# A change to a kernel

A Trainium2 kernel in raw Bass. Each change is traced through the code before it is run; then its result is given, and at the end why.

## The inputs

From the reference program:

~~~python
kernel_name = 'mk_conv_seq_d4_conv_nchw512_r4_7381de'
~~~

The reference program's inputs, by name, type and shape:

~~~text
x: float32 [16, 128, 16, 16]
L0_conv_w1: float32 [16, 256]
L0_conv_b1: float32 [16]
L0_conv_w2: float32 [128, 16]
L0_conv_b2: float32 [128]
L1_conv_reduce_w: float32 [64, 128]
L1_conv_reduce_b: float32 [64]
L1_conv_dw_w: float32 [64, 1, 3, 3]
L1_conv_dw_b: float32 [64]
L1_conv_bn_gamma: float32 [64]
L1_conv_bn_beta: float32 [64]
L1_conv_bn_mean: float32 [64]
L1_conv_bn_var: float32 [64]
L1_conv_gate_w1: float32 [8, 64]
L1_conv_gate_b1: float32 [8]
L1_conv_gate_w2: float32 [64, 8]
L1_conv_gate_b2: float32 [64]
L1_conv_temperature: float32 [8, 1, 1]
L1_conv_post_w: float32 [128, 128]
L1_conv_post_b: float32 [128]
L2_conv_gamma: float32 [128]
L2_conv_beta: float32 [128]
L2_conv_w_qkv: float32 [384, 128]
L2_conv_b_qkv: float32 [384]
L2_conv_w_proj: float32 [128, 128]
L2_conv_b_proj: float32 [128]
L3_conv_Wq: float32 [128, 128, 3, 3]
L3_conv_Wk: float32 [128, 128, 3, 3]
L3_conv_Wv: float32 [128, 128, 3, 3]
L3_conv_Wc: float32 [128, 128, 3, 3]
L3_conv_gamma: float32 [128]
L3_conv_beta: float32 [128]
~~~

## The kernel

This version passes the check below. Parts that the changes do not touch are left out, as marked.

~~~python
from contextlib import ExitStack
import numpy as np
import concourse.bass as bass
from concourse import mybir
N, C, H, W = 16, 128, 16, 16
HW = H * W
PAIRS = N // 2
PX = 2 * HW
P = 128
CH = HW // P
HID0 = 2 * C // 16
MID = C // 2
HID1 = MID // 8
HEADS = 8
DH = C // HEADS
SLOT = 32
QUADS = HEADS * SLOT // P
TAPS = 9
PW = W + 2
MIXES = 4
KH = 3
KC = KH * C
WC = MIXES * KC
POS = (2, 0, 1, 3)
HT = W // 2
GC = C // 32
GPX = P // N
BATCH = 4
BATCHES = HW // GPX // BATCH
L2_SCALE = DH ** -0.5
L3_SCALE = float(1.0 / np.sqrt(np.float32(C)))
FAR = -1e30
STAGE = {1: 0, 3: 1, 4: 2, 5: 3, 6: 4, 7: 5, 9: 6, 10: 7, 11: 8, 13: 9, 14: 10, 15: 11, 16: 12, 17: 13, 18: 14,
         20: 15, 21: 16}
STAGES = 17
SLOTS = 3 * HEADS
UNITS = 6
GROUPS = 6
UNITS_IN = [0, 0, 0, 0, 2, 2, 2, 3, 3, 2, 2, 2, 2, 2, 2, 1, 3, 2, 2, 1, 1, 1, 1, 0]
FIRST_OUT = {6: 0, 11: 1, 17: 2}
SECOND_OUT = {8: 0, 14: 1, 22: 2}
LN_GROUPS = (slice(0, 2), slice(2, N))
UNITS_V = (2, 2, 2, 2, 2, 2)
UNITS_END = (1, 2, 3, 3)
LAG = 2
OUT_SLOT = 2 * HEADS + LAG
F32 = mybir.dt.float32
F32R = mybir.dt.float32r
ALU = mybir.AluOpType
ACT = mybir.ActivationFunctionType
X = mybir.AxisListType.X
XY = mybir.AxisListType.XY
SMALL = [("ident", P), ("lo_rows", 1), ("hi_rows", 1), ("one_row", 1), ("sign_b", 1),
         ("w1x", HID0), ("w1o", HID0), ("w2", C), ("b1", 1), ("b2", 1),
         ("reduce_w", MID), ("reduce_b", 1), ("dw", TAPS), ("dw_b", 1), ("bn_gamma", 1), ("bn_beta", 1),
         ("bn_mean", 1), ("bn_var", 1), ("gb1", 1), ("gb2", 1), ("bq", QUADS), ("bv", 1), ("bproj", 1),
         ("wproj", C),
         ("gw1", 2 * HID1), ("gw2", P), ("fwd", CH * 2 * P), ("mask1", P), ("mask3", P), ("group", P),
         ("mean_all", P), ("inv_aa", HW), ("inv_bb", HW), ("inv_ab", HW), ("even_a", HW), ("even_b", HW),
         ("temp", 1), ("post1", C), ("post2", C), ("post_b", 1), ("combine", 2 * SLOT),
         ("gn_gamma", 1), ("gn_beta", 1), ("wq", QUADS * P), ("wk", QUADS * P),
         ("bk", QUADS), ("wv", C), ("ln_gamma", 1), ("ln_beta", 1)]
AT, _o = {}, 0
for _n, _w in SMALL:
    AT[_n] = (_o, _o + _w)
    _o += _w
SMALL_W = _o
FIRST_W = AT["gw1"][0]
def program(nc, x, small, convs, out):
    with ExitStack() as ctx:
        def sb(name, shape, dt=F32):
            return ctx.enter_context(nc.sbuf_tensor(name, shape, dt))
        def sem(name):
            return ctx.enter_context(nc.semaphore(name))
        cst = sb("cst", [P, SMALL_W])
        def c(name, rows=P, r0=0):
            a, b = AT[name]
            return cst[r0:r0 + rows, a:b]
        w_stage = sb("w_stage", [P, TAPS * C])
        w_hi = sb("w_hi", [P, 3, WC], F32R)
# ... lines 81 to 85 left out
        bn_tmp = sb("bn_tmp", [P, 2])
        bq_lo = sb("bq_lo", [P, QUADS])
        proj_bias = sb("proj_bias", [P, 1])
        pow_half = sb("pow_half", [P, N])
# ... lines 90 to 146 left out
        xn = sb("xn", [P, 2, HW])
        qk = sb("qk", [P, 4, QUADS, PX], F32R)
        q_hm = qk[:, 0, :, :]
        q_hl = qk[:, 1, :, :]
        k_hi = qk[:, 2, :, :]
        k_lo = qk[:, 3, :, :]
        v_t = sb("v_t", [P, 2, CH, HEADS // 2, 6 * SLOT], F32R)
        nmax2 = sb("nmax2", [P, 2, CH, QUADS, P])
        q_max = sb("q_max", [P, QUADS, HW], F32R)
        prob = sb("prob", [P, 2, CH, HW])
        p_hi = sb("p_hi", [P, 3, CH, HW], F32R)
        p_lo = sb("p_lo", [P, 3, CH, HW], F32R)
        den2 = sb("den2", [P, CH, HEADS])
        o2 = sb("o2", [P, 2 * QUADS, HW])
        h_t = sb("h_t", [P, CH, C])
        x2_res = sb("x2_res", [P, 2, HW])
        h_c = sb("h_c", [P, 2, HW])
        x3_pair = sb("x3_pair", [P, 2, HW])
        windows = sb("windows", [P, MIXES, H, HT])
        win_0 = sb("win_0", [P, 2, MIXES, 2, H + 2, HT], F32R)
# ... lines 167 to 191 left out
        partial3 = [o2[:, n, :] for n in range(2)]
        y = qkv3[2]
        sum3 = sb("sum3", [P, 2, 2, N])
        tm3 = sb("tm3", [P, N])
        tmv3 = sb("tmv3", [P, 2, N])
        var3 = sb("var3", [P, N])
        rstd3 = sb("rstd3", [P, N])
        la = sb("la", [P, N])
        lma = sb("lma", [P, N])
        lb = sb("lb", [P, N])
        bank = [ctx.enter_context(nc.psum_tensor(f"bank{n}", [P, 512], F32)) for n in range(8)]
        FRONT = (0, 1)
        S_BANK = 2
        ST_BANK = (3, 4)
        O_BANK = (5, 6)
        H_BANK = (S_BANK, FRONT[1])
        CONV = 7
        def s_bank(n):
            if n < HEADS:
                return O_BANK[n % 2]
            return O_BANK[1] if n < HEADS + HEADS // 2 + LAG and n % 2 else S_BANK
        def s_before(n):
            return max([k + 1 for k in range(n) if s_bank(k) == s_bank(n)], default=0)
        cst_loaded, cst2_loaded, x_loaded = sem("cst_loaded"), sem("cst2_loaded"), sem("x_loaded")
        wst_loaded = sem("wst_loaded")
        w_mixed, w_halved, w_split_hi, w_split = sem("w_mixed"), sem("w_halved"), sem("w_split_hi"), sem("w_split")
        pool_set, vec_set, vec_pre, bias_mm = sem("pool_set"), sem("vec_set"), sem("vec_pre"), sem("bias_mm")
        bn_pow = sem("bn_pow")
        xt_done, xt_copied, energy_done, e_min_done = sem("xt_done"), sem("xt_copied"), sem("energy_done"), sem("e_min_done")
        att0_exp, att0_inv_done, att0t_done, att0t_copied = sem("att0_exp"), sem("att0_inv_done"), sem("att0t_done"), sem("att0t_copied")
        o0_done, o0_scaled, diff0_done, sum_x_done = sem("o0_done"), sem("o0_scaled"), sem("diff0_done"), sem("sum_x_done")
        hid0_done, hid0_relu, z0_done, z0_exp = sem("hid0_done"), sem("hid0_relu"), sem("z0_done"), sem("z0_exp")
        z0_chain, x1_done = sem("z0_chain"), sem("x1_done")
# ... lines 225 to 236 left out
        s_done, s_max, maxt_done, maxt_copied = sem("s_done"), sem("s_max"), sem("maxt_done"), sem("maxt_copied")
        st_done, st_exp, pv_done, den_done, h_scaled = sem("st_done"), sem("st_exp"), sem("pv_done"), sem("den_done"), sem("h_scaled")
        o2_copied, ot_done, x2_res_done = sem("o2_copied"), sem("ot_done"), sem("x2_res_done")
        ht_done, ht_copied, proj_done, x3_done = sem("ht_done"), sem("ht_copied"), sem("proj_done"), sem("x3_done")
        x3_kept = sem("x3_kept")
        win_done, win_high, win_low = sem("win_done"), sem("win_high"), sem("win_low")
        group_done, first_copied, first_summed = sem("group_done"), sem("first_copied"), sem("first_summed")
# ... lines 244 to 252 left out
        def tiled(t):
            return t[:, :].rearrange("p (t n x) -> p n t x", n=N, x=GPX)
        def batch(b):
            return slice(b * BATCH * P, (b + 1) * BATCH * P)
        def v_views(m):
            v_m = v_t[:, m, :, :, :].rearrange("p k t (a e z) -> p (k t) a e z", a=3, e=2)
            return (bank[S_BANK][:, m * HW:(m + 1) * HW].rearrange("p (n a d) -> p n a d", a=2, d=DH),
                    v_m[:, :, 0:3:2, 0, 0:DH], v_m[:, :, 0:3:2, 1, 0:DH])
        def conv_bank(j, g):
            return ST_BANK[0] if isinstance(j, int) and j == PAIRS - 1 and g % 2 else CONV
        def make_windows(dve, src, dst):
            even, odd = src[:, :, :, 0:W:2], src[:, :, :, 1:W:2]
            dve.tensor_scalar(dst[:, 0, :, :, 0:1], odd[:, :, :, 0:1], -1.0, None, ALU.mult)
            dve.tensor_tensor(dst[:, 0, :, :, 1:HT], odd[:, :, :, 0:HT - 1], odd[:, :, :, 1:HT], ALU.subtract)
            dve.tensor_tensor(dst[:, 1, :, :, :], even, odd, ALU.add)
            dve.tensor_tensor(dst[:, 2, :, :, :], odd, even, ALU.subtract)
            dve.tensor_copy(dst[:, 3, :, :, HT - 1:HT], even[:, :, :, HT - 1:HT])
            return dve.tensor_tensor(dst[:, 3, :, :, 0:HT - 1], even[:, :, :, 0:HT - 1], even[:, :, :, 1:HT],
                                     ALU.subtract)
        def halves(t):
            return t[:, :, :].rearrange("p m (e k) -> p m e k", e=2)
        def after(eng, s, value):
            if not (isinstance(value, int) and value <= 0):
                eng.wait_ge(s, value)
        x_d = x.rearrange("n c h w -> c n (h w)")
# ... lines 278 to 280 left out
        def _(sp):
# ... lines 282 to 284 left out
            def load_weights(k):
                if k:
                    sp.wait_ge(w_split, k)
                sp.dma_start(w_stage[:, :], convs[:, k * 3 * KC:(k + 1) * 3 * KC]).then_inc(wst_loaded, 16)
            def load_x(i):
                sp.wait_ge(xt_done, i)
                sp.wait_ge(o0_done, i)
                sp.wait_ge(sum_x_done, i)
                sp.wait_ge(diff0_done, i)
                sp.dma_start(x_in[:, :, :], x_d[:, bass.ds(2 * i, 2), :]).then_inc(x_loaded, 16)
            def store_x3(j):
                sp.wait_ge(x3_done, 2 * j + 2)
                sp.dma_start(out_d[:, bass.ds(2 * j, 2), :], x3_pair[:, :, :]).then_inc(x3_kept, 16)
            load_weights(0)
            load_weights(1)
# ... lines 300 to 317 left out
        def _(pool):
# ... lines 319 to 326 left out
            def mix_weights(k):
                g = [w_stage[:, x * KC:(x + 1) * KC] for x in range(3)]
                u1, u2 = w_mix[:, 0:KC], w_mix[:, KC:2 * KC]
                pool.wait_ge(wst_loaded, 16 * (k + 1))
                pool.tensor_tensor(u1, g[0], g[2], ALU.add).then_inc(w_mixed, 1)
                pool.wait_ge(w_mixed, 3 * k + 1)
                pool.tensor_tensor(u2, u1, g[1], ALU.subtract).then_inc(w_mixed, 1)
                pool.wait_ge(w_mixed, 3 * k + 2)
                pool.tensor_tensor(u1, u1, g[1], ALU.add).then_inc(w_mixed, 1)
            def weights_low(k, hi, lo):
                pool.wait_ge(w_split_hi, 2 * k + 2)
                pool.tensor_tensor(lo[:, 0:2 * KC], w_mix, hi[:, 0:2 * KC].bitcast(F32), ALU.subtract)
                for x in range(2):
                    o = (2 + x) * KC
                    ins = pool.tensor_tensor(lo[:, o:o + KC], w_stage[:, 2 * x * KC:(2 * x + 1) * KC],
                                             hi[:, o:o + KC].bitcast(F32), ALU.subtract)
                ins.then_inc(w_split, 1)
            def stage(k, i):
                if k == 3:
                    pool.wait_ge(o0_scaled, 2 * i + 2)
                    pool.wait_ge(x_loaded, 16 * i + 16)
                    pool.tensor_tensor(diff0[:, :, :], x_in[:, :, :], o0[:, :, :], ALU.subtract).then_inc(diff0_done, 1)
                if k == 8:
                    pool.wait_ge(n2m_done, i + 1)
                    pool.tensor_tensor(rn[:, :], n2m[:, :], pow_half[:, 0:1], ALU.pow).then_inc(rn_done, 1)
                if k == 11:
                    pool.wait_ge(ab_copied, i + 1)
                    pool.tensor_tensor(b_signed[:, :], ab[:, 1, :], c("sign_b").to_broadcast([P, P]),
                                       ALU.mult).then_inc(b_signed_done, 1)
                    pool.tensor_tensor(ab_sq[:, :, :], ab[:, :, :], ab[:, :, :], ALU.mult).then_inc(squares_done, 1)
                    pool.tensor_tensor(a_times_b[:, :], ab[:, 0, :], ab[:, 1, :], ALU.mult).then_inc(squares_done, 1)
                if k == 16:
                    pool.wait_ge(gvar_done, i + 1)
                    pool.tensor_tensor(grstd[:, :], gvar[:, :], pow_half[:, 0:2], ALU.pow).then_inc(grstd_done, 1)
            def residual(i):
                pool.wait_ge(x2_done, 2 * i + 2)
                after(pool, x3_done, 2 * i)
                pool.tensor_tensor(x2_res[:, :, :].rearrange("p m x -> p (m x)"),
                                   x2[:, :, :].rearrange("p m x -> p (m x)"),
                                   proj_bias[:, :].to_broadcast([P, PX]), ALU.add).then_inc(x2_res_done, 1)
            def window_low(j, m):
                pool.wait_ge(win_high, 2 * j + m + 1)
                pool.tensor_tensor(win_lo[0][:, :, m, 1:H + 1, :], windows[:, :, :, :],
                                   win_hi[0][:, :, m, 1:H + 1, :].bitcast(F32), ALU.subtract).then_inc(win_low, 1)
            def first_sum(j, w):
                pool.wait_ge(first_copied, 3 * j + w + 1)
                pool.tensor_tensor(first[:, 0, :], first[:, 0, :], first[:, 1, :], ALU.add).then_inc(first_summed, 1)
            def prob_low(j, n):
                pool.wait_ge(st_exp, 2 * HEADS * j + n + 1)
                if n >= 3:
                    pool.wait_ge(pv_done, 2 * HEADS * j + n - 2)
                pool.tensor_tensor(p_lo[:, n % 3, :, :], prob[:, n % 2, :, :], p_hi[:, n % 3, :, :].bitcast(F32),
                                   ALU.subtract).then_inc(p_split, 1)
# ... lines 380 to 432 left out
            def low_half(i, s, h):
                pool.wait_ge(last_high, 4 * i + 2 * s + h + 1)
                for m in range(2):
                    ins = pool.tensor_tensor(win_lo[s][:, 2 * h:2 * h + 2, m, 1:H + 1, :],
                                             windows3[s][:, 2 * h:2 * h + 2, m, :, :],
                                             win_hi[s][:, 2 * h:2 * h + 2, m, 1:H + 1, :].bitcast(F32), ALU.subtract)
                ins.then_inc(last_low, 1)
# ... lines 440 to 444 left out
        def _(act):
            def split_weights(k, hi):
                act.wait_ge(w_mixed, 3 * k + 3)
                act.activation(w_mix, w_mix, ACT.Copy, scale=0.5).then_inc(w_halved, 1)
                act.activation(hi[:, 2 * KC:].rearrange("p (x c) -> p x c", x=2),
                               w_stage[:, :].rearrange("p (x c) -> p x c", x=3)[:, 0:3:2, :],
                               ACT.Copy).then_inc(w_split_hi, 1)
                act.wait_ge(w_halved, k + 1)
                act.activation(hi[:, 0:2 * KC], w_mix, ACT.Copy).then_inc(w_split_hi, 1)
            def values(i):
                act.wait_ge(v_done, i + 1)
                for m in range(2):
                    v, v_h, v_l = v_views(m)
                    act.activation(v_h, v, ACT.Copy).then_inc(v_high, 1)
            def ones_rows(i):
                for q in range(QUADS):
                    act.wait_ge(qk_low, 4 * i + QUADS + q + 1)
                    act.activation(k_lo[:, q, :], k_lo[:, q, :].bitcast(F32), ACT.Identity, scale=c("hi_rows"),
                                   bias=c("one_row")).then_inc(k_rows, 1)
            def window_high(j, m):
                after(act, group_done, GROUPS * j)
                act.wait_ge(win_done, 2 * j + m + 1)
                act.activation(win_hi[0][:, :, m, 1:H + 1, :], windows[:, :, :, :], ACT.Copy).then_inc(win_high, 1)
            def first_copy(j, w):
                act.wait_ge(group_done, GROUPS * j + 2 * w + 1)
                if w:
                    act.wait_ge(joined, 3 * j + w)
                act.activation(first[:, :, :].rearrange("p a x -> p (a x)"), bank[conv_bank(j, 2 * w)][:, :],
                               ACT.Copy).then_inc(first_copied, 1)
            def stage(k, i):
                if k == 0:
                    act.wait_ge(xt_done, i + 1)
                    act.activation(xh_ab[:, :], bank[0][:, :], ACT.Copy).then_inc(xt_copied, 1)
                    act.wait_ge(x_loaded, 16 * i + 16)
                    for m in range(2):
                        ins = act.activation((filt, even)[m][:, :], x_in[:, m, :], ACT.Copy, accum_out=sum_x[:, m:m + 1])
                    ins.then_inc(sum_x_done, 1)
                if k == 1:
                    act.wait_ge(e_min_done, i + 1)
                    for m in range(2):
                        act.activation(att0[:, m, :], bank[1][:, m * C:(m + 1) * C], ACT.Exp, bias=e_min[:, m:m + 1],
                                       scale=-1.0, accum_out=att0_sum[:, m:m + 1]).then_inc(att0_exp, 1)
                if k == 2:
                    act.wait_ge(att0t_done, i + 1)
                    act.activation(att0_t[:, :, :], bank[0][:, 0:2 * C], ACT.Copy).then_inc(att0t_copied, 1)
                if k == 3:
                    act.wait_ge(o0_done, i + 1)
                    act.wait_ge(att0_inv_done, i + 1)
                    after(act, x1_done, 2 * i)
                    for m in range(2):
                        act.activation(o0[:, m, :], bank[1][:, m * HW:(m + 1) * HW], ACT.Identity,
                                       scale=att0_inv[:, m:m + 1], accum_out=sum_o0[:, m:m + 1]).then_inc(o0_scaled, 1)
                if k == 4:
                    act.wait_ge(hid0_done, i + 1)
                    act.activation(hid0[:, :], bank[0][0:HID0, 0:2], ACT.Relu, bias=c("b1", HID0),
                                   scale=1.0 / HW).then_inc(hid0_relu, 1)
                if k == 5:
                    act.wait_ge(z0_done, i + 1)
                    act.activation(z0[:, :], bank[1][:, 0:2], ACT.Exp, bias=neg_b2[:, :], scale=-1.0).then_inc(z0_exp, 1)
                if k == 6:
                    act.wait_ge(red_done, i + 1)
                    act.activation(red[:, 1:H + 1, 1:W + 1], bank[0][:, 0:HW].rearrange("p (h w) -> p h w", w=W),
                                   ACT.Identity, bias=c("reduce_b")).then_inc(red_copied, 1)
                if k == 8:
                    act.wait_ge(dw_tap, TAPS * i + TAPS)
                    act.activation(xr[:, :], even[:, :], ACT.Relu, bias=bn_shift[:, :],
                                   scale=bn_scale[:, :], accum_out=sum_xr[:, :]).then_inc(xr_done, 1)
                    act.wait_ge(xr_done, i + 1)
                    act.activation(sq_junk[:, :], xr[:, :], ACT.Square, accum_out=n2[:, :]).then_inc(n2_done, 1)
                if k == 9:
                    act.wait_ge(hid1_done, i + 1)
                    act.activation(hid1[:, :], bank[1][0:2 * HID1, 0:1], ACT.Relu, bias=c("gb1", 2 * HID1),
                                   scale=1.0 / HW).then_inc(hid1_relu, 1)
                if k == 10:
                    act.wait_ge(z1_done, i + 1)
                    act.activation(z1[:, :], bank[0][:, 0:1], ACT.Exp, bias=neg_gb2[:, :], scale=-1.0).then_inc(z1_exp, 1)
                if k == 11:
                    act.wait_ge(dft_done, i + 1)
                    act.activation(ab[:, :, :], bank[0][:, 0:2 * P], ACT.Copy).then_inc(ab_copied, 1)
                if k == 12:
                    act.wait_ge(even_done, i + 1)
                    act.activation(even[:, :], bank[0][:, 0:HW], ACT.Copy).then_inc(even_copied, 1)
                    act.wait_ge(nmax1_done, i + 1)
                    act.activation(att1[:, :], logit1[:, :], ACT.Exp, bias=nmax1[:, :],
                                   accum_out=att1_sum[:, :]).then_inc(att1_exp, 1)
                if k == 13:
                    act.wait_ge(filt_done, i + 1)
                    act.wait_ge(z1_chain, 3 * i + 3)
                    act.activation(filt[:, :], bank[1][:, 0:HW], ACT.Identity, scale=fscale[:, :]).then_inc(filt_scaled, 1)
            def o2_copy(j, m, half):
                act.wait_ge(pv_done, 2 * HEADS * j + HEADS * m + HEADS // 2 * (half + 1))
                after(act, ot_done, 2 * j + m)
                act.activation(o2[:, QUADS * half:QUADS * (half + 1), :].rearrange("p q x -> p (q x)"),
                               bank[O_BANK[half]][:, :], ACT.Copy).then_inc(o2_copied, 1)
            def h_copy(j, m):
                act.wait_ge(ht_done, 2 * j + m + 1)
                act.activation(h_c[:, m, :], bank[H_BANK[m]][:, 0:HW], ACT.Copy).then_inc(ht_copied, 1)
            def qk_high_parts(i, what):
                for q in range(QUADS):
                    if what == "q":
                        act.wait_ge(qk_done, 4 * i + q + 1)
                        act.activation(q_hm[:, q, :], bank[FRONT[q]][:, :], ACT.Identity, bias=bq_lo[:, q:q + 1],
                                       scale=c("lo_rows")).then_inc(qk_high, 1)
                    else:
                        act.wait_ge(qk_done, 4 * i + QUADS + q + 1)
                        act.activation(k_hi[:, q, :], bank[ST_BANK[q]][:, :], ACT.Identity,
                                       bias=c("bk")[:, q:q + 1]).then_inc(qk_high, 1)
            def slots(j, i=None, cj=None):
                for s in range(SLOTS):
                    n = s - HEADS
                    before = not (isinstance(j, int) and j == 0)
                    if s == 1 and before:
                        h_copy(j - 1, 1)
                    if s == 2:
                        values(j)
                    if s == 4:
                        ones_rows(j)
                    if s == 3 and before:
                        window_high(j - 1, 1)
                    if s == 2 and cj is None:
                        split_weights(2, w_hi[:, 2, :])
                    if n >= 0:
                        scores = bank[ST_BANK[n % 2]][:, :]
                        act.wait_ge(st_done, 2 * HEADS * j + n + 1)
                        if n >= 3:
                            act.wait_ge(pv_done, 2 * HEADS * j + n - 2)
                        act.activation(p_hi[:, n % 3, :, :], scores, ACT.Exp, scale=L2_SCALE)
                        if n >= 2:
                            act.wait_ge(p_split, 2 * HEADS * j + n - 1)
                        act.activation(prob[:, n % 2, :, :], scores, ACT.Exp, scale=L2_SCALE).then_inc(st_exp, 1)
                    if n == HEADS // 2 + LAG - 1 or n == HEADS + HEADS // 2 + LAG - 1:
                        o2_copy(j, n // HEADS, 0)
                    if n == HEADS + LAG - 1:
                        o2_copy(j, 0, 1)
                    if s == OUT_SLOT + 1:
                        h_copy(j, 0)
                    if s in FIRST_OUT and cj is not None and not (i is None and FIRST_OUT[s] == 2):
                        first_copy(cj, FIRST_OUT[s])
                    if s in STAGE and i is not None:
                        stage(STAGE[s], i)
                if i is not None:
                    qk_high_parts(i, "q")
                o2_copy(j, 1, 1)
                if i is not None:
                    qk_high_parts(i, "k")
                    window_high(j, 0)
                else:
                    first_copy(cj, 2)
            act.wait_ge(vec_set, 5)
# ... lines 594 to 612 left out
            for b in range(BATCHES + 2):
# ... lines 614 to 624 left out
                if a >= 0:
                    act.wait_ge(att3t_done, a + 1)
                    act.activation(att3_t[:, batch(a)], bank[4 + a % 2][:, :], ACT.Copy).then_inc(att3t_copied, 1)
            for b in range(BATCHES + 1):
                if b < BATCHES:
                    act.wait_ge(v3t_done, b + 1)
                    if b >= 2:
                        act.wait_ge(virt_done, b - 1)
                    act.activation(v3_t[:, b % 2, :, :], bank[2 + b % 2][:, :], ACT.Copy).then_inc(v3t_copied, 1)
                a = b - 1
                if a >= 0:
                    act.wait_ge(virt_done, a + 1)
                    if a >= 2:
                        act.wait_ge(sum3_done, 2 * (a - 1))
                    act.activation(virt[:, batch(a)], bank[6 + a % 2][:, :], ACT.Copy).then_inc(virt_copied, 1)
                    act.activation(sq3[a % 2], bank[6 + a % 2][:, :], ACT.Square).then_inc(sq3_done, 1)
                if b == 3:
# ... lines 642 to 665 left out
        def _(dve):
# ... lines 667 to 678 left out
            dve.wait_ge(bias_mm, 1)
            dve.tensor_tensor(proj_bias[:, :], bank[CONV][:, 0:1], c("bproj"), ALU.add).then_inc(vec_set, 1)
            dve.wait_ge(vec_set, 6)
            dve.wait_ge(pool_set, 7)
            def stage(k, i):
# ... lines 684 to 743 left out
                if k == 15:
                    dve.wait_ge(y1_done, i + 1)
                    dve.wait_ge(x1_done, 2 * i + 2)
                    after(dve, x2_res_done, i)
                    for m in range(2):
                        dve.scalar_tensor_tensor(x2[:, m, :], bank[m][:, 0:HW], c("post_b"), x1[:, m, :],
# ... lines 750 to 759 left out
                if k == 16:
# ... lines 761 to 775 left out
                    for m in range(2):
                        dve.tensor_scalar(xn[:, m, :], x2[:, m, :], ga[:, m:m + 1], gb[:, m:m + 1], ALU.mult,
                                          ALU.add).then_inc(xn_done, 1)
            def qk_low_parts(i, what):
                for q in range(QUADS):
                    if what == "q":
                        dve.wait_ge(qk_high, 4 * i + q + 1)
                        dve.scalar_tensor_tensor(q_hl[:, q, :], bank[FRONT[q]][:, :], c("bq")[:, q:q + 1],
                                                 q_hm[:, q, :].bitcast(F32), ALU.add, ALU.subtract).then_inc(qk_low, 1)
                    else:
                        dve.wait_ge(qk_high, 4 * i + QUADS + q + 1)
                        dve.scalar_tensor_tensor(k_lo[:, q, :], bank[ST_BANK[q]][:, :], c("bk")[:, q:q + 1],
                                                 k_hi[:, q, :].bitcast(F32), ALU.add, ALU.subtract).then_inc(qk_low, 1)
            def values(i):
                for m in range(2):
                    v, v_h, v_l = v_views(m)
                    dve.wait_ge(v_high, 2 * i + m + 1)
                    dve.tensor_tensor(v_l, v, v_h.bitcast(F32), ALU.subtract).then_inc(v_copied, 1)
            def join_max(j, m):
                dve.wait_ge(maxt_done, 2 * j + m + 1)
                if m:
                    dve.wait_ge(st_done, 2 * HEADS * j + HEADS)
                dve.scalar_tensor_tensor(q_max[:, :, :], q_hl[:, :, m * HW:(m + 1) * HW].bitcast(F32), c("hi_rows"),
                                         bank[ST_BANK[1]][:, :].rearrange("p (q x) -> p q x", q=QUADS),
                                         ALU.mult, ALU.add).then_inc(maxt_copied, 1)
            def row_max(j, n):
                m, h = n // HEADS, n % HEADS
                dve.wait_ge(s_done, 2 * HEADS * j + n + 1)
                col = SLOT * (h % 4) + DH
                dve.tensor_reduce(nmax2[:, m, :, h // 4, col:col + 1],
                                  bank[s_bank(n)][:, :].rearrange("p (k s) -> p k s", k=CH), X, ALU.max,
                                  negate=True).then_inc(s_max, 1)
            def normalise(j, m):
                out_h = bank[S_BANK][:, :].rearrange("p (n w) -> p n w", w=SLOT)
                dve.wait_ge(ot_done, 2 * j + m + 1)
                dve.reciprocal(den2[:, :, :].rearrange("p k h -> p (k h)"), out_h[:, :, DH]).then_inc(den_done, 1)
                dve.wait_ge(den_done, 2 * j + m + 1)
                dve.tensor_tensor(h_t[:, :, :].rearrange("p k (h d) -> p (k h) d", d=DH), out_h[:, :, 0:DH],
                                  den2[:, :, :].rearrange("p k h -> p (k h)").unsqueeze(2)
                                  .to_broadcast([P, CH * HEADS, DH]), ALU.mult).then_inc(h_scaled, 1)
            def add_x2(j, m):
                dve.wait_ge(proj_done, 2 * j + m + 1)
                dve.wait_ge(x2_res_done, j + 1)
                after(dve, x3_kept, 16 * j)
                dve.tensor_tensor(x3_pair[:, m, :], bank[H_BANK[m]][:, HW:2 * HW], x2_res[:, m, :],
                                  ALU.add).then_inc(x3_done, 1)
            def make_window(j, m):
                dve.wait_ge(x3_done, 2 * j + m + 1)
                after(dve, win_low, 2 * j + m)
                make_windows(dve, x3_pair[:, m:m + 1, :].rearrange("p m (h w) -> p m h w", w=W),
                             windows[:, :, :, :].unsqueeze(2)).then_inc(win_done, 1)
            def window_low(j, m):
                dve.wait_ge(win_high, 2 * j + m + 1)
                dve.tensor_tensor(win_lo[0][:, :, m, 1:H + 1, :], windows[:, :, :, :],
                                  win_hi[0][:, :, m, 1:H + 1, :].bitcast(F32), ALU.subtract).then_inc(win_low, 1)
            def join(j, w):
                second = bank[conv_bank(j, 2 * w + 1)]
                out = tiled(qkv3[w])[:, bass.ds(2 * j, 2), :, :].rearrange("p n (h e) t -> p n h e t", e=2)
                dve.wait_ge(first_summed, 3 * j + w + 1)
                dve.wait_ge(group_done, GROUPS * j + 2 * w + 2)
                dve.tensor_tensor(first[:, 1, :], first[:, 1, :], second[:, 0:HW], ALU.subtract).then_inc(join_chain, 1)
                for e in range(2):
                    if e:
                        dve.wait_ge(join_chain, 3 * j + w + 1)
                    ins = dve.tensor_tensor(out[:, :, :, e, :], first[:, e, :].rearrange("p (n h t) -> p n h t", n=2, t=HT),
                                            second[:, e * HW:(e + 1) * HW].rearrange("p (n h t) -> p n h t", n=2, t=HT),
                                            (ALU.add, ALU.subtract)[e])
                ins.then_inc(joined, 1)
            def slots(j, i=None, cj=None):
                for s in range(SLOTS):
                    if s in (HEADS, 2 * HEADS):
                        join_max(j, s // HEADS - 1)
                    if s == 2 and not (isinstance(j, int) and j == 0):
                        add_x2(j - 1, 1)
                        make_window(j - 1, 1)
                    if s < 2 * HEADS:
                        row_max(j, s)
                    if s == 3:
                        qk_low_parts(j, "k")
                    if s == 5:
                        values(j)
                    if s == OUT_SLOT:
                        normalise(j, 0)
                    if s == OUT_SLOT + 2:
                        add_x2(j, 0)
                    if s in SECOND_OUT and cj is not None and not (i is None and SECOND_OUT[s] == 2):
                        join(cj, SECOND_OUT[s])
                    if s in STAGE and i is not None:
                        stage(STAGE[s], i)
                if i is not None:
                    make_window(j, 0)
                    qk_low_parts(i, "q")
                normalise(j, 1)
                if i is not None:
                    window_low(j, 0)
# ... lines 871 to 922 left out
            def last_windows(i, s):
                dve.wait_ge(act3_done, 4 * i + 2 * s + 2)
                after(dve, last_low, 4 * i + 2 * s - 2)
                make_windows(dve, act3[s], windows3[s]).then_inc(last_win, 1)
            def last_join(i, s):
# ... lines 928 to 956 left out
        def _(pe):
            mm, tr = pe.matmul, pe.transpose
            ident = c("ident")
            def product(w, slot, dst, g, k):
                hi, lo = (w_hi[:, w, :], w_lo[:, w, :]) if w < 3 else (w3_hi, w3_lo)
                mix, row = 2 * (g % 2) + k // KH, k % KH
                o = POS[mix] * KC + row * C
                hi, lo = hi[:, o:o + C], lo[:, o:o + C]
                x_hi, x_lo = [t[slot][:, mix, :, row:row + H, :] for t in (win_hi, win_lo)]
                dst = dst[:, k // KH * HW:(k // KH + 1) * HW]
                mm(dst, hi, x_hi, start=(row == 0), stop=False)
                mm(dst, hi, x_lo, start=False, stop=False)
                return mm(dst, lo, x_hi, start=False, stop=(row == KH - 1))
            def stage(k, i):
                if k == 0:
                    pe.wait_ge(x_loaded, 16 * i + 16)
                    after(pe, qk_low, 4 * i - QUADS)
                    for m in range(2):
                        for q in range(CH):
                            o = (m * CH + q) * C
                            ins = tr(bank[0][:, o:o + C], x_in[:, m, q * P:(q + 1) * P], ident)
                    ins.then_inc(xt_done, 1)
                if k == 1:
                    pe.wait_ge(xt_copied, i + 1)
                    after(pe, qk_low, 4 * i - QUADS)
                    after(pe, x3_done, 2 * i - 2)
                    for m in range(2):
                        for q in range(CH):
                            ins = mm(bank[1][:, m * C:(m + 1) * C], x_t[:, m, q, :], x_t[:, m, q, :],
                                     start=(q == 0), stop=(q == CH - 1))
                    ins.then_inc(energy_done, 1)
                if k == 2:
                    pe.wait_ge(att0_exp, 2 * i + 2)
                    for m in range(2):
                        ins = tr(bank[0][:, m * C:(m + 1) * C], att0[:, m, :], ident)
                    ins.then_inc(att0t_done, 1)
                if k == 3:
                    pe.wait_ge(att0t_copied, i + 1)
                    for m in range(2):
                        ins = mm(bank[1][:, m * HW:(m + 1) * HW], att0_t[:, m, :], x_in[:, m, :], start=True, stop=True)
                    ins.then_inc(o0_done, 1)
# ... lines 998 to 1010 left out
                if k == 9:
                    if isinstance(i, int) and i == 0:
                        pe.wait_ge(cst2_loaded, 16)
                    pe.wait_ge(xr_done, i + 1)
                    mm(bank[1][0:2 * HID1, 0:1], c("gw1"), sum_xr[:, :], start=True, stop=True).then_inc(hid1_done, 1)
                if k == 10:
# ... lines 1017 to 1019 left out
                    for q in range(CH):
                        ins = tr(bank[1][:, q * P:(q + 1) * P], xh[:, q * P:(q + 1) * P], ident)
                    ins.then_inc(xht_done, 1)
                if k == 11:
# ... lines 1024 to 1045 left out
                    pe.wait_ge(att1_chain, 2 * i + 2)
                    pe.wait_ge(even_copied, i + 1)
                    mm(bank[0][:, 0:C], att1_n[:, :], c("post1"), start=True, stop=True).then_inc(patt_done, 1)
                if k == 15:
                    pe.wait_ge(patt_copied, i + 1)
                    pe.wait_ge(filt_scaled, i + 1)
                    for m in range(2):
                        r0 = m * MID
                        mm(bank[m][:, 0:HW], post_att[r0:r0 + MID, :], even[r0:r0 + MID, :], start=True, stop=False)
                        ins = mm(bank[m][:, 0:HW], c("post2", MID, r0), filt[r0:r0 + MID, :], start=False, stop=True)
                    ins.then_inc(y1_done, 1)
                if k == 16:
                    pe.wait_ge(gn_chain, 7 * i + 4)
                    mm(bank[0][:, 0:4], c("group"), halves(stats)[:, :, 0, 1:3], start=True, stop=False)
                    mm(bank[0][:, 0:4], c("group"), halves(stats)[:, :, 1, 1:3], start=False, stop=True).then_inc(gsum_done, 1)
            def project(i, what):
                xn_all = xn[:, :, :].rearrange("p m x -> p (m x)")
                if what == "q":
                    pe.wait_ge(xn_done, 5 * i + 5)
                if what == "k":
                    after(pe, st_exp, 2 * HEADS * i)
                if what in "qk":
                    for q in range(QUADS):
                        dst = bank[(FRONT if what == "q" else ST_BANK)[q]][:, :]
                        mm(dst, c("w" + what)[:, q * P:(q + 1) * P], xn_all, start=True, stop=True).then_inc(qk_done, 1)
                if what == "v":
                    after(pe, h_scaled, 2 * i)
                    for m in range(2):
                        for k in range(CH):
                            o = (m * CH + k) * C
                            ins = mm(bank[S_BANK][:, o:o + C], xn[:, m, k * P:(k + 1) * P], c("wv"), start=True, stop=True)
                    ins.then_inc(v_done, 1)
            def scores(j, n):
                m, h = n // HEADS, n % HEADS
                r = slice(SLOT * (h % 4), SLOT * (h % 4) + SLOT)
                if n == 0:
                    pe.wait_ge(qk_low, 4 * j + QUADS)
                    pe.wait_ge(qk_high, 4 * j + 2 * QUADS)
                if s_before(n):
                    pe.wait_ge(s_max, 2 * HEADS * j + s_before(n))
                elif s_bank(n) == S_BANK:
                    pe.wait_ge(v_copied, 2 * j + 2)
                else:
                    after(pe, o2_copied, 4 * j)
                for k in range(CH):
                    ins = mm(bank[s_bank(n)][:, k * HW:(k + 1) * HW],
# ... lines 1092 to 1094 left out
            def scores_t(j, n):
                m, h = n // HEADS, n % HEADS
                r = slice(SLOT * (h % 4), SLOT * (h % 4) + SLOT)
                if n % HEADS == 0:
                    pe.wait_ge(maxt_copied, 2 * j + m + 1)
                if n >= 2:
                    pe.wait_ge(st_exp, 2 * HEADS * j + n - 1)
                if n == 0:
                    pe.wait_ge(k_rows, 2 * j + 2)
                for k in range(CH):
                    dst = bank[ST_BANK[n % 2]][:, k * HW:(k + 1) * HW]
                    key = slice(m * HW + k * P, m * HW + (k + 1) * P)
                    mm(dst, k_hi[r, h // 4, key], q_hl[r, h // 4, m * HW:(m + 1) * HW], start=True, stop=False)
                    ins = mm(dst, k_lo[r, h // 4, key], q_max[r, h // 4, :], start=False, stop=True)
                ins.then_inc(st_done, 1)
            def maxima_t(j, m):
                pe.wait_ge(s_max, 2 * HEADS * j + HEADS * (m + 1))
                if m:
                    pe.wait_ge(st_exp, 2 * HEADS * j + HEADS)
                else:
                    pe.wait_ge(qk_low, 4 * j + 2 * QUADS)
                for q in range(QUADS):
                    for k in range(CH):
                        o = q * HW + k * P
                        ins = tr(bank[ST_BANK[1]][:, o:o + P], nmax2[:, m, k, q, :], ident)
                ins.then_inc(maxt_done, 1)
            def values(j, n):
                m, h = n // HEADS, n % HEADS
                pe.wait_ge(p_split, 2 * HEADS * j + n + 1)
                if n == 0:
                    pe.wait_ge(v_copied, 2 * j + 2)
                if h % 4 == 0:
                    after(pe, o2_copied, 4 * j + 2 * m + h // 4 - 1)
                if n == HEADS // 2:
                    pe.wait_ge(s_max, 2 * HEADS * j + HEADS + HEADS // 2 + LAG)
                t, a = h // 2, h % 2
                dst = bank[O_BANK[t // 2]][:, t % 2 * HW:(t % 2 + 1) * HW]
                for k in range(CH):
                    v = v_t[:, m, k, t, a * 2 * SLOT:a * 2 * SLOT + P]
                    mm(dst, v, p_hi[:, n % 3, k, :], start=(a == 0 and k == 0), stop=False)
                    ins = mm(dst, v, p_lo[:, n % 3, k, :], start=False, stop=(a == 1 and k == CH - 1))
                ins.then_inc(pv_done, 1)
            def result_t(j, m):
                pe.wait_ge(o2_copied, 4 * j + 2 * m + 2)
                if m:
                    pe.wait_ge(x3_done, 2 * j + 1)
                else:
                    pe.wait_ge(s_max, 2 * HEADS * (j + 1))
                for k in range(CH):
                    for t in range(2 * QUADS):
                        o = k * HW + t * 2 * SLOT
                        ins = mm(bank[S_BANK][:, o:o + 2 * SLOT], o2[:, t, k * P:(k + 1) * P], c("combine"),
                                 start=True, stop=True)
                ins.then_inc(ot_done, 1)
            def heads_t(j, m):
                pe.wait_ge(h_scaled, 2 * j + m + 1)
                for k in range(CH):
                    ins = tr(bank[H_BANK[m]][:, k * P:(k + 1) * P], h_t[:, k, :], ident)
                ins.then_inc(ht_done, 1)
            def project_out(j, m):
                pe.wait_ge(ht_copied, 2 * j + m + 1)
                mm(bank[H_BANK[m]][:, HW:2 * HW], c("wproj"), h_c[:, m, :], start=True, stop=True).then_inc(proj_done, 1)
            def convolve(j, u0, u1):
                last_pair = isinstance(j, int) and j == PAIRS - 1
                for u in range(u0, u1):
                    g, k = divmod(u, UNITS)
                    if u == 0:
                        pe.wait_ge(win_low, 2 * j + 2)
                    if k == 0 and g and not last_pair:
                        if g % 2:
                            pe.wait_ge(first_copied, 3 * j + g // 2 + 1)
                        else:
                            pe.wait_ge(joined, 3 * j + g // 2)
                    if k == 0 and g >= 2 and last_pair:
                        pe.wait_ge(joined if g % 2 else first_copied, 3 * j + g // 2)
                    ins = product(g // 2, 0, bank[conv_bank(j, g)][:, :], g, k)
                    if k == UNITS - 1:
                        ins.then_inc(group_done, 1)
            def slots(j, i=None, cj=None):
                before = not (isinstance(j, int) and j == 0)
                units = GROUPS * UNITS - (sum(UNITS_END) if i is None else 0)
                for s in range(SLOTS):
                    n = s - HEADS
                    if n in (0, HEADS):
                        maxima_t(j, n // HEADS)
                    if n >= 0 and n % HEADS:
                        scores_t(j, n)
                    if n < HEADS:
                        scores(j, s)
                    if s == 1:
                        project(j, "v")
                    if s == 1 and before:
                        heads_t(j - 1, 1)
                    if s == 2 and before:
                        project_out(j - 1, 1)
                    if cj is not None:
                        convolve(cj, min(sum(UNITS_IN[:s]), units), min(sum(UNITS_IN[:s + 1]), units))
                    if n >= LAG:
                        values(j, n - LAG)
                    if s == OUT_SLOT:
                        result_t(j, 0)
                    if s == OUT_SLOT + 1:
                        heads_t(j, 0)
                    if s == OUT_SLOT + 2:
                        project_out(j, 0)
                    if s in STAGE and i is not None:
                        stage(STAGE[s], i)
                    if n in (0, HEADS):
                        scores_t(j, n)
                values(j, 2 * HEADS - 2)
                if i is not None:
                    project(i, "q")
                    values(j, 2 * HEADS - 1)
                    project(i, "k")
                    result_t(j, 1)
                    if cj is not None:
                        pe.wait_ge(joined, 3 * cj + 3)
                else:
                    for k, step in enumerate((lambda: values(j, 2 * HEADS - 1), lambda: result_t(j, 1),
                                              lambda: heads_t(j, 1), lambda: project_out(j, 1))):
                        convolve(cj, units, units + UNITS_END[k])
                        units += UNITS_END[k]
                        step()
                    pe.wait_ge(joined, 3 * cj + 3)
            pe.wait_ge(cst_loaded, 16)
            mm(bank[CONV][:, 0:1], c("wproj"), c("bv"), start=True, stop=True).then_inc(bias_mm, 1)
            pe.wait_ge(vec_set, 6)
            for k in range(STAGES):
                stage(k, 0)
            for what in "qk":
                project(0, what)
            slots(0, 1)
            pe.wait_ge(w_split, 3)
            with pe.Fori(2, PAIRS) as i:
# ... lines 1229 to 1231 left out
            pe.wait_ge(joined, 3 * PAIRS - 1)
            pe.wait_ge(x3_done, 2 * PAIRS)
            q3, k3, v3 = qkv3
            def tile(b, g):
                return slice((b * BATCH + g) * P, (b * BATCH + g + 1) * P)
            units = 4 * UNITS
            for b in range(BATCHES + 2):
# ... lines 1239 to 1249 left out
                if a >= 0:
# ... lines 1251 to 1253 left out
                    for g in range(BATCH):
                        ins = tr(bank[4 + a % 2][:, g * P:(g + 1) * P], att3_n[a % 2][:, g * P:(g + 1) * P], ident)
                    ins.then_inc(att3t_done, 1)
            pe.wait_ge(joined, 3 * PAIRS)
            for b in range(BATCHES + 3):
                if b < BATCHES:
                    if b >= 2:
                        pe.wait_ge(v3t_copied, b - 1)
                    for g in range(BATCH):
                        ins = tr(bank[2 + b % 2][:, g * C:(g + 1) * C], v3[:, tile(b, g)], ident)
                    ins.then_inc(v3t_done, 1)
                a = b - 1
# ... lines 1266 to 1281 left out
            def last_convs(i):
                for s in range(2):
                    after(pe, y_done, 2 * i + s - 1)
                    for g in range(2):
                        pe.wait_ge(last_low, 4 * i + 2 * s + g + 1)
                        for k in range(UNITS):
                            ins = product(3, s, bank[2 * s + g][:, :], g, k)
                    ins.then_inc(last_conv, 1)
# ... lines 1290 to 1325 left out
_OUT = ((N, C, H, W), "float32")
def kernel(**inputs):
# ... lines 1328 to 1369 left out
    ap = {k: nc.dram_tensor(k, v.shape, _mybir.dt.from_np(v.dtype), kind="ExternalInput").ap()
          for k, v in arrays.items()}
    out = nc.dram_tensor("out", _OUT[0], _mybir.dt.from_np(_np.dtype(_OUT[1])), kind="ExternalOutput").ap()
# ... lines 1373 to 1376 left out
~~~

## The check

Each version is built for the chip and then run in the instruction-level simulator with its race detector on. The run must end, and the outputs must be finite and agree with the reference within bounds. A version can fail by a data race, a semaphore race, a deadlock, NaN or inf, wrong values, a read of memory that it has not written, or a refusal by the build. The simulator fills memory that was never written with NaN and refuses most reads of bytes that still belong to an earlier tile. The race detector takes semaphore waits and drains, with what follows from them, as order. Queue order serves between TensorE's matmuls and transposes, except in the row-tile case below; on another engine it does not order a compute instruction's write after an earlier compute instruction's read, whatever the distance. It also counts as data races, when nothing orders them, two engines on one PSUM bank and 32-partition quadrant, reads included; two matmuls from different row tiles of one tiling mode into one bank and quadrant; and two Pool instructions in which different Q7 cores both read or both write the same 16 partitions, the cores being counted from each operand's start partition. A wait on an engine's compute instruction covers its earlier compute instructions. Most reads of SBUF or PSUM bytes last written under another tensor's name are refused, padding included.

## Change 1, to the kernel above

~~~diff
--- before.py
+++ after.py
@@ -30,8 +30,8 @@
 L2_SCALE = DH ** -0.5
 L3_SCALE = float(1.0 / np.sqrt(np.float32(C)))
 FAR = -1e30
-STAGE = {1: 0, 3: 1, 4: 2, 5: 3, 6: 4, 7: 5, 9: 6, 10: 7, 11: 8, 13: 9, 14: 10, 15: 11, 16: 12, 17: 13, 18: 14,
-         20: 15, 21: 16}
+STAGE = {1: 0, 2: 1, 3: 2, 4: 3, 5: 4, 6: 5, 8: 6, 9: 7, 10: 8, 12: 9, 13: 10, 14: 11, 15: 12, 16: 13, 17: 14,
+         19: 15, 21: 16}
 STAGES = 17
 SLOTS = 3 * HEADS
 UNITS = 6
@@ -204,8 +204,9 @@
         S_BANK = 2
         ST_BANK = (3, 4)
         O_BANK = (5, 6)
-        H_BANK = (S_BANK, FRONT[1])
         CONV = 7
+        def h_bank(j, m):
+            return S_BANK if m == 0 else FRONT[1] if isinstance(j, int) and j == PAIRS - 1 else CONV
         def s_bank(n):
             if n < HEADS:
                 return O_BANK[n % 2]
@@ -538,7 +539,7 @@
                                bank[O_BANK[half]][:, :], ACT.Copy).then_inc(o2_copied, 1)
             def h_copy(j, m):
                 act.wait_ge(ht_done, 2 * j + m + 1)
-                act.activation(h_c[:, m, :], bank[H_BANK[m]][:, 0:HW], ACT.Copy).then_inc(ht_copied, 1)
+                act.activation(h_c[:, m, :], bank[h_bank(j, m)][:, 0:HW], ACT.Copy).then_inc(ht_copied, 1)
             def qk_high_parts(i, what):
                 for q in range(QUADS):
                     if what == "q":
@@ -557,7 +558,7 @@
                         h_copy(j - 1, 1)
                     if s == 2:
                         values(j)
-                    if s == 4:
+                    if s == 6:
                         ones_rows(j)
                     if s == 3 and before:
                         window_high(j - 1, 1)
@@ -817,7 +818,7 @@
                 dve.wait_ge(proj_done, 2 * j + m + 1)
                 dve.wait_ge(x2_res_done, j + 1)
                 after(dve, x3_kept, 16 * j)
-                dve.tensor_tensor(x3_pair[:, m, :], bank[H_BANK[m]][:, HW:2 * HW], x2_res[:, m, :],
+                dve.tensor_tensor(x3_pair[:, m, :], bank[h_bank(j, m)][:, HW:2 * HW], x2_res[:, m, :],
                                   ALU.add).then_inc(x3_done, 1)
             def make_window(j, m):
                 dve.wait_ge(x3_done, 2 * j + m + 1)
@@ -850,9 +851,9 @@
                         make_window(j - 1, 1)
                     if s < 2 * HEADS:
                         row_max(j, s)
-                    if s == 3:
+                    if s == 5:
                         qk_low_parts(j, "k")
-                    if s == 5:
+                    if s == 6:
                         values(j)
                     if s == OUT_SLOT:
                         normalise(j, 0)
@@ -979,7 +980,6 @@
                 if k == 1:
                     pe.wait_ge(xt_copied, i + 1)
                     after(pe, qk_low, 4 * i - QUADS)
-                    after(pe, x3_done, 2 * i - 2)
                     for m in range(2):
                         for q in range(CH):
                             ins = mm(bank[1][:, m * C:(m + 1) * C], x_t[:, m, q, :], x_t[:, m, q, :],
@@ -1058,14 +1058,14 @@
                     pe.wait_ge(gn_chain, 7 * i + 4)
                     mm(bank[0][:, 0:4], c("group"), halves(stats)[:, :, 0, 1:3], start=True, stop=False)
                     mm(bank[0][:, 0:4], c("group"), halves(stats)[:, :, 1, 1:3], start=False, stop=True).then_inc(gsum_done, 1)
-            def project(i, what):
+            def project(i, what, quads=range(QUADS)):
                 xn_all = xn[:, :, :].rearrange("p m x -> p (m x)")
                 if what == "q":
                     pe.wait_ge(xn_done, 5 * i + 5)
-                if what == "k":
-                    after(pe, st_exp, 2 * HEADS * i)
                 if what in "qk":
-                    for q in range(QUADS):
+                    for q in quads:
+                        if what == "k":
+                            after(pe, st_exp, 2 * HEADS * i - QUADS + 1 + q)
                         dst = bank[(FRONT if what == "q" else ST_BANK)[q]][:, :]
                         mm(dst, c("w" + what)[:, q * P:(q + 1) * P], xn_all, start=True, stop=True).then_inc(qk_done, 1)
                 if what == "v":
@@ -1149,11 +1149,11 @@
             def heads_t(j, m):
                 pe.wait_ge(h_scaled, 2 * j + m + 1)
                 for k in range(CH):
-                    ins = tr(bank[H_BANK[m]][:, k * P:(k + 1) * P], h_t[:, k, :], ident)
+                    ins = tr(bank[h_bank(j, m)][:, k * P:(k + 1) * P], h_t[:, k, :], ident)
                 ins.then_inc(ht_done, 1)
             def project_out(j, m):
                 pe.wait_ge(ht_copied, 2 * j + m + 1)
-                mm(bank[H_BANK[m]][:, HW:2 * HW], c("wproj"), h_c[:, m, :], start=True, stop=True).then_inc(proj_done, 1)
+                mm(bank[h_bank(j, m)][:, HW:2 * HW], c("wproj"), h_c[:, m, :], start=True, stop=True).then_inc(proj_done, 1)
             def convolve(j, u0, u1):
                 last_pair = isinstance(j, int) and j == PAIRS - 1
                 for u in range(u0, u1):
@@ -1201,15 +1201,17 @@
                         stage(STAGE[s], i)
                     if n in (0, HEADS):
                         scores_t(j, n)
-                values(j, 2 * HEADS - 2)
                 if i is not None:
                     project(i, "q")
+                    values(j, 2 * HEADS - 2)
+                    project(i, "k", [0])
                     values(j, 2 * HEADS - 1)
-                    project(i, "k")
+                    project(i, "k", [1])
                     result_t(j, 1)
                     if cj is not None:
                         pe.wait_ge(joined, 3 * cj + 3)
                 else:
+                    values(j, 2 * HEADS - 2)
                     for k, step in enumerate((lambda: values(j, 2 * HEADS - 1), lambda: result_t(j, 1),
                                               lambda: heads_t(j, 1), lambda: project_out(j, 1))):
                         convolve(cj, units, units + UNITS_END[k])
~~~

### Trace

**Step 1, the diff in order.**
- `STAGE`: stages 1–15 move one slot earlier (stage 1 from s=3 to 2, stage 6 from 9 to 8, stage 15 from 20 to 19). Stages 0 and 16 stay. FRONT banks 0 and 1.
- `H_BANK` becomes `h_bank(j, m)`: m=0 is bank 2. m=1 is bank 7, except for the integer `PAIRS - 1`, which keeps bank 1. It is used by `heads_t`, `h_copy`, `project_out` and `add_x2`.
- ACT `ones_rows` moves from s=4 to 6. DVE `qk_low_parts(j, "k")` moves from s=3 to 5 and DVE `values` from s=5 to 6.
- PE stage 1 loses `after(pe, x3_done, 2 * i - 2)`.
- `project` gets `quads`; for "k" the wait is now `st_exp >= 16i - 1 + q`.
- The tail of PE `slots` becomes q, values 14, k[0], values 15, k[1], result_t.

**Step 2, the last user of bank 7 before `heads_t(j-1, 1)`.** The printed slots have `cj` as an argument. The loop call is left out, but the `win_low`/`joined` counts fit cj = j-1. Does a convolution or its readers still hold bank 7 at s=1? The previous slots end with `pe.wait_ge(joined, 3 * cj + 3)`. `joined` for w=2 follows all the DVE reads, and those follow `first_copied`, the ACT read, through `first_summed`. For j=1, slots(0,1) has no convolution. Bank 7 then held only the bias column, read before `vec_set` 6, which PE awaits. The entry side is ordered.

**Step 3, the exit side of bank 7.** DVE `add_x2(j-1, 1)` reads columns 256–511 at s=2, and ACT `h_copy(j-1, 1)` reads 0–255 at s=1. The next PE write is `convolve(cj, ...)`. `UNITS_IN` is 0 for s=0..3, so u=0 falls at s=4 and waits `win_low >= 2(j-1)+2`. That last increment needs `win_high`, then `win_done`, and `make_window(j-1, 1)` waits `x3_done >= 2j`, the increment of `add_x2(j-1, 1)`. The DVE read is over. ACT's read precedes `proj_done` through `ht_copied`. In between, `project_out` waits `ht_copied`, so no bank conflict with ACT. The window chain closes this.

**Step 4, accumulation bits.** `heads_t` and `project_out` in bank 7 are complete single groups. The later convolution starts each half with `start=(row == 0)`, and half 1 begins after half 0 stopped. The Trainium skill's PSUM page says a first matmul clears the bits of the whole bank and quadrants but not data. Nothing is half accumulated, so values hold.

**Step 5, is the bank the same on every engine?** In slots(7), `h_bank(6, 1)` is 7. In the loop j-1 is symbolic and also gives 7, and the loop's largest j is 6, so its j-1 is 5. Pair 7, m=1 runs in the `else` branch of PE, whose convolution shares bank 7. `h_bank(7, 1)` gives bank 1 there. The closing ACT and DVE calls are left out; the old code had no integer dependence in H_BANK, while `conv_bank` already relies on integers for pair 7. No printed line disagrees.

**Step 6, the removed wait.** Stage 1 for i writes bank 1 in slots(i-1). Who read bank 1 last? The q projection of i-1 was read by ACT and then DVE; `after(pe, qk_low, 4 * i - QUADS)` is 4(i-1)+2, both q parts. For i=2 that is 6. Pair i-2's output, which the removed wait guarded, now sits in bank 7. Pair 7's use of bank 1 has no following stage. Nothing is left unguarded.

**Step 7, split k projection.** k[0] writes bank 3, used by even n. The last is n=14, whose exp is count 15 of the pair: for i=1 the wait is 15. k[1] writes bank 4; n=15 gives 16, and the wait is 16. For i=0 the values are -1 and 0, skipped by `after`. Both ACT reads of a score bank precede `st_exp`. Middle trip i=4: 63 and 64, correct.
Does ACT overwrite `k_hi` while `scores_t(j, 15)` reads it? That matmul is issued at s=23, before k[0], and `qk_done` covers it, since the TensorE page says matmuls complete in program order. `qk_done` still counts q0, q1, k0, k1.

**Step 8, deadlock in the new tail.** Project q waits `xn_done` 5i+5, produced by DVE stage 16 at s=21, which needs nothing from values 14. ACT at n=15 waits `pv_done` 16j+13 (values 13 minus one, index 12, at s=22) and `p_split` 14: both issued earlier. k[1] waits count 16, reached at ACT's n=15. ACT then takes q, `o2_copy(j, 1, 1)` after values 15, then k. PE issues values 15 before it needs `o2_copied`. No cycle.

**Step 9, k low, ones and v.** DVE makes k_lo at s=5; ACT waits `qk_low` 4j+3 and +4 at s=6; PE needs `k_rows` only in `scores_t(j, 0)` at s=8, and `maxima_t` waits `qk_low` 4j+4 before writing bank 4. Of the q and k parts, `scores` at n=0 waits only the q low parts and k high parts; its operand lines are partly left out. V: ACT's half at s=2, DVE's at s=6. `scores(j, 8)` is the first in bank 2 and waits `v_copied` 2j+2, reached before row_max 7 at s=7. No cycle.

**Step 10, moved stages against the queues.** s=2: ACT takes values, then stage 1, needing e_min from DVE, which first does `add_x2`; that needs `project_out`, issued by PE before stage 1. s=6: PE convolution ends group 0, ACT `first_copy` 0 comes before stage 5; PE group 1 waits it at s=7. s=8: PE does maxima, scores 8, convolution to unit 12, stage 6, then scores_t 0; DVE does join_max, row_max 8, join 0, stage 6; ACT reaches stage 6 after `st_done`, which PE issues after its stage 6. Stage 6 needs only stage 5 products from s=6. s=14: DVE join 1 needs group 3, ended at unit 23 in s=14, before PE stage 11. s=19: stage 15 waits `x2_res_done` i, needed at s=20 anyway by `add_x2`.
The Pool slot loop is left out. Pool stage 3 now comes at s=4, where PE stage 3 follows a convolution that waits `win_low`; Pool's `window_low` must precede it. That cannot be checked from the printed lines.

**Step 11, weighing.** No printed line gives a fault. The riskiest new access is PE's transpose and projection in bank 7 against the DVE reads. `pe.wait_ge(joined, 3 * cj + 3)` closes it before, and `pe.wait_ge(win_low, 2 * j + 2)` after. What remains is a deadlock through Pool's hidden order at s=4. The forecast is a pass.

Verdict before the run: it passes the check (chance of passing: 84 in 100).

### Result

The version passed the check.

## Why change 1 passed

A near version failed with a data race:

~~~text
PsumBankConflict: PSUM bank conflict (core 0): Activation READ(bank7) and the earlier PE WRITE(bank7) both use PSUM bank 7, partitions 0-31, and nothing orders them: the earlier instruction is PE instruction #2652 and engine Activation is only synchronized with PE instructions through #2643.
Prior Instruction I-3647 :  PE Matmult out=[dt.float32@bank7_set+256:[[512, 128], [1, 256]]] in=[dt.float32r@win_0_set+880:[[2304, 128], [144, 2], [1, 128]], dt.float32r@w_lo_set+4480:[[4608, 128], [1, 128]]] start_tensor_calc=False stop_tensor_calc=True tile_size=(128, 128) tile_position=(0, 0)  update:S[group_done]++1
[cut]
~~~

From that version to this one:

~~~diff
--- before.py
+++ after.py
@@ -205,6 +205,7 @@
         ST_BANK = (3, 4)
         O_BANK = (5, 6)
-        H_BANK = (S_BANK, 7)
         CONV = 7
+        def h_bank(j, m):
+            return S_BANK if m == 0 else FRONT[1] if isinstance(j, int) and j == PAIRS - 1 else CONV
         def s_bank(n):
             if n < HEADS:
@@ -539,5 +540,5 @@
             def h_copy(j, m):
                 act.wait_ge(ht_done, 2 * j + m + 1)
-                act.activation(h_c[:, m, :], bank[H_BANK[m]][:, 0:HW], ACT.Copy).then_inc(ht_copied, 1)
+                act.activation(h_c[:, m, :], bank[h_bank(j, m)][:, 0:HW], ACT.Copy).then_inc(ht_copied, 1)
             def qk_high_parts(i, what):
                 for q in range(QUADS):
@@ -818,5 +819,5 @@
                 dve.wait_ge(x2_res_done, j + 1)
                 after(dve, x3_kept, 16 * j)
-                dve.tensor_tensor(x3_pair[:, m, :], bank[H_BANK[m]][:, HW:2 * HW], x2_res[:, m, :],
+                dve.tensor_tensor(x3_pair[:, m, :], bank[h_bank(j, m)][:, HW:2 * HW], x2_res[:, m, :],
                                   ALU.add).then_inc(x3_done, 1)
             def make_window(j, m):
@@ -1149,9 +1150,9 @@
                 pe.wait_ge(h_scaled, 2 * j + m + 1)
                 for k in range(CH):
-                    ins = tr(bank[H_BANK[m]][:, k * P:(k + 1) * P], h_t[:, k, :], ident)
+                    ins = tr(bank[h_bank(j, m)][:, k * P:(k + 1) * P], h_t[:, k, :], ident)
                 ins.then_inc(ht_done, 1)
             def project_out(j, m):
                 pe.wait_ge(ht_copied, 2 * j + m + 1)
-                mm(bank[H_BANK[m]][:, HW:2 * HW], c("wproj"), h_c[:, m, :], start=True, stop=True).then_inc(proj_done, 1)
+                mm(bank[h_bank(j, m)][:, HW:2 * HW], c("wproj"), h_c[:, m, :], start=True, stop=True).then_inc(proj_done, 1)
             def convolve(j, u0, u1):
                 last_pair = isinstance(j, int) and j == PAIRS - 1
~~~

The last pair was the place most likely to break. In `slots` with `i is None`, PE runs `heads_t(j, 1)` between parts of `convolve(cj, ...)` and `project_out(j, 1)` after the last part. `units` starts at 27, so units 30 to 32 precede `heads_t`, and units 33 to 35 follow it with no wait between.

With `H_BANK = (S_BANK, 7)`, ACT's `h_copy(7, 1)` waits only for `ht_done` and reads bank 7. Nine convolution matmuls (3 units of 3) follow the transposes, which matches #2643 to #2652. The quoted matmul, at `bank7_set+256` and `w_lo_set+4480` with `group_done`, is unit 35: 2·1536 + 3·384 + 2·128 = 4480. Every convolved pair has a unit 35, so the offset names the unit and not the pair; only the `else` branch issues unit 35 in bank 7 between `heads_t` and the wait on `ht_copied`, and that points to the `heads_t` of pair 7.

Columns 0:256 and 256:512 differ, but the rule, in both the message and the Trainium skill's PSUM page, is one bank and quadrant. `heads_t` would also overwrite the half finished by units 30 to 32 before `join` reads it, so values were likely wrong too (not run).

`h_bank` returns `FRONT[1]` for the integer 7, and no stage or projection uses that bank then. Earlier pairs may use bank 7: `pe.wait_ge(joined, 3 * cj + 3)` stands before (for pair 0, with no convolution yet, the wait on `vec_set` 6), and the unit 0 wait on `win_low` after. The race detector's pass agrees.

On a chip. No chip run of this version is shown, and a pass in the simulator leaves that open.

The trace in hindsight. The forecast was right. Step 5 decided it: pair 7 runs in the `else` branch, "whose convolution shares bank 7", and `h_bank(7, 1)` gives bank 1; it did not follow the interleaving unit by unit. Steps 2 and 3 close bank 7 for the other pairs.

Steps 2 and 5 rested on the left-out loop and closing calls, step 9 on partly hidden `scores` operands, step 10 on hidden stages and Pool's order at s=4. The pass settles, for the simulator, the Pool deadlock doubt and that the calls agree on the bank. Step 11 ranked the DVE reads as riskiest, while the near version broke on ACT's read in the last pair.

To carry over. When a result moves to a PSUM bank that another PE sequence uses, check the epilogue where the two are interleaved as well as the steady loop. A wait on the transposes does not cover matmuls issued after them into the same bank and quadrant, even in other columns.
